# A change to a kernel

A Trainium2 kernel in raw Bass. Each change is traced through the code before it is run; then its result is given, and at the end why.

## The inputs

From the reference program:

~~~python
kernel_name = 'mk_vit_tower_d1_tok_img1024_r4_26cbeb'
~~~

The reference program's inputs, by name, type and shape:

~~~text
x: float32 [32, 3, 112, 112]
L0_tok_W: float32 [256, 768]
L0_tok_b: float32 [256]
L0_attn_w_attn: float32 [256, 768]
L0_attn_w_proj: float32 [256, 256]
L0_attn_lambda_q1: float32 [8]
L0_attn_lambda_q2: float32 [8]
L0_attn_lambda_k1: float32 [8]
L0_attn_lambda_k2: float32 [8]
L0_attn_gamma: float32 [16]
L0_ffn_Wg: float32 [16, 256]
L0_ffn_We_gate: float32 [16, 128, 256]
L0_ffn_We_up: float32 [16, 128, 256]
L0_ffn_We_down: float32 [16, 256, 128]
L0_ffn_Ws_gate: float32 [512, 256]
L0_ffn_Ws_up: float32 [512, 256]
L0_ffn_Ws_down: float32 [256, 512]
L0_ffn_Wsg: float32 [1, 256]
~~~

## The kernel

This version passes the check below. Parts that the changes do not touch are left out, as marked.

~~~python
from contextlib import ExitStack
import concourse.bass as bass
from concourse import mybir
F32 = mybir.dt.float32
F32R = mybir.dt.float32r
BF16 = mybir.dt.bfloat16
I32 = mybir.dt.int32
U32 = mybir.dt.uint32
ALU = mybir.AluOpType
ACT = mybir.ActivationFunctionType
AX = mybir.AxisListType
IMAGES, S, D, PIX = 32, 49, 256, 768
TOK = IMAGES * S
TT = 2 * S
NT = TOK // TT
WTP = 3
KP = PIX // 128
KD = D // 128
HP = 8
VW = 34
SLOT = 64
PARTS = 6
QPART = (0, 0, 1, 1, 0, 2)
KPART = (0, 1, 0, 1, 2, 0)
CHUNK = 4 * S
NCHUNK = TOK // CHUNK
E, TOPK, HID, SH_HID = 16, 2, 128, 512
BLK = 128
NBLK = (TOK * TOPK + E * (BLK - 1)) // BLK
YR = 8
SH = 8 * S
NSH = TOK // SH
SH1 = 2
SB = SH_HID // 128
EGU = E * KD * 2 * HID
WE = EGU + E * D
SGU = SB * KD * 2 * HID
WSH = SGU + SB * D
STG = 1024
EPS = 1e-5
LAMBDA_INIT = 0.8 - 0.6
BIG = -1e30
C_ID = 0
C_UP = C_ID + 128
C_ONE = C_UP + 128
C_SEL = C_ONE + 128
C_MASK = C_SEL + 128
C_RESET = C_MASK + S
C_IOTA = C_RESET + E * NT
C_BLK = C_IOTA + E
C_END = C_BLK + NBLK
def constants():
# ... lines 53 to 57 left out
    c[:, C_ONE:C_ONE + 128] = 1.0
    c[:S, C_SEL:C_SEL + 128] = p[:S, None] == (p[None, :] % SLOT)
    c[:S, C_MASK:C_MASK + S] = np.where(p[None, :S] > p[:S, None], BIG, 0.0)
    c[:, C_RESET:C_RESET + E * NT] = (np.arange(E * NT) % NT != 0)
# ... lines 62 to 64 left out
def build(nc, xt, wt, tb, wa, wp, gam, lam, wg, we, wsh, cst, out):
    ctx = ExitStack()
    with ctx:
        V, A, T, G, SP = nc.vector, nc.scalar, nc.tensor, nc.gpsimd, nc.sync
        def sem(name):
            return ctx.enter_context(nc.semaphore(name))
        def bc(ap, shape):
            return ap.broadcast_to(shape)
        slots_x = nc.dram_tensor("slots_x", (NBLK * BLK, D), F32, kind="Internal").ap()
        slots_y = nc.dram_tensor("slots_y", (NBLK * BLK, D), F32, kind="Internal").ap()
        h2_dram = nc.dram_tensor("h2_dram", (TOK, D), F32, kind="Internal").ap()
        acc_dram = nc.dram_tensor("acc_dram", (TOK, D), F32, kind="Internal").ap()
        def keep(name, shape, dt=F32):
            return ctx.enter_context(nc.sbuf_tensor(name, shape, dt))
# ... lines 79 to 91 left out
        early = ExitStack()
        def ea(name, shape, dt=F32):
            return early.enter_context(nc.sbuf_tensor(name, shape, dt))
        wa_h = ea("wa_h", [128, KD, 3 * D], F32R)
        wa_l = ea("wa_l", [128, KD, 3 * D], F32R)
        wpr = ea("wpr", [128, 2, D])
        wpg = ea("wpg", [128, 2, D])
        wp_h = ea("wp_h", [128, 2, D], F32R)
        wp_l = ea("wp_l", [128, 2, D], F32R)
        wg_sb = ea("wg_sb", [128, KD, E + 1])
        gam_sb = ea("gam_sb", [128, 1])
        lam_sb = ea("lam_sb", [128, 4, 8])
        lamt = ea("lamt", [128, 2, 8])
        lam2 = ea("lam2", [128, 2])
        laml = ea("laml", [128, 2])
        lamd = ea("lamd", [128, 1])
        neglam = ea("neglam", [128, 1])
        bias = ea("bias", [TT, D])
        h = ea("h", [TT, NT, D])
        hT_h = ea("hT_h", [128, KD, TOK], F32R)
        hT_l = ea("hT_l", [128, KD, TOK], F32R)
        vst = ea("vst", [TT, NT, HP, VW])
        vx = [ea(f"vx{n}", [TT, 2, HP * VW]) for n in range(4)]
        sel_bf = ea("sel_bf", [S, 128], BF16)
        mask_bf = ea("mask_bf", [S, 8, S], BF16)
        zero = ea("zero", [128, 1280])
        three = ea("three", [128, 2 * HP])
        first = ExitStack()
        def fa(name, shape, dt=F32):
            return first.enter_context(nc.sbuf_tensor(name, shape, dt))
        wraw = fa("wraw", [128, KP * D])
        wt_h = fa("wt_h", [128, KP, D], F32R)
        wt_l = fa("wt_l", [128, KP, D], F32R)
        war = fa("war", [128, KD, 3 * D])
        xr = [fa(f"xr{n}", [128, KP, TT]) for n in range(2)]
        x_h = [fa(f"x_h{n}", [128, KP, TT], F32R) for n in range(2)]
        x_l = [fa(f"x_l{n}", [128, KP, TT], F32R) for n in range(2)]
        st1 = [fa(f"st1{n}", [TT, 6]) for n in range(2)]
        mv1 = [fa(f"mv1{n}", [TT, 2]) for n in range(2)]
        ve1 = [fa(f"ve1{n}", [TT, 1]) for n in range(2)]
        ln1 = [fa(f"ln1{n}", [TT, 1]) for n in range(2)]
        y1 = [fa(f"y1{n}", [TT, 1]) for n in range(2)]
        yx1 = [fa(f"yx1{n}", [TT, 1]) for n in range(2)]
        yn1 = [fa(f"yn1{n}", [TT, 1]) for n in range(2)]
# ... lines 136 to 139 left out
        rest = [ea(f"rest{n}", [128, CHUNK]) for n in range(2)]
        Qs = [ea(f"Qs{n}", [112, 2 * HP, CHUNK], BF16) for n in range(2)]
        Ks = [ea(f"Ks{n}", [112, 2 * HP, CHUNK], BF16) for n in range(2)]
        smax = [ea(f"smax{n}", [128, 8]) for n in range(2)]
        Sm = [ea(f"Sm{n}", [128, 4, TT]) for n in range(2)]
        PT = [ea(f"PT{n}", [TT, 4, 128]) for n in range(2)]
        rz = ea("rz", [128, 8])
        on = ea("on", [128, 8, 16])
        att = [ea(f"att{n}", [128, 2, HP, 16]) for n in range(2)]
        sq = ea("sq", [128, 2 * HP, 16])
        ms = ea("ms", [128, 2 * HP])
        ms2 = ea("ms2", [128, 2 * HP])
        lnr = ea("lnr", [128, 2 * HP])
        r0 = ea("r0", [128, 2 * HP])
        nt1 = ea("nt1", [128, 2 * HP])
        nt2 = ea("nt2", [128, 2 * HP])
        nt3 = ea("nt3", [128, 2 * HP])
        rr = ea("rr", [128, 2 * HP])
        ao = ea("ao", [128, 2, HP, 16])
        aT_h = ea("aT_h", [128, 2, 2, S], F32R)
        aT_l = ea("aT_l", [128, 2, 2, S], F32R)
# ... lines 161 to 173 left out
        def la(name, shape, dt=F32):
            return ctx.enter_context(nc.sbuf_tensor(name, shape, dt))
# ... lines 176 to 186 left out
        def ma(name, shape, dt=F32):
            return middle.enter_context(nc.sbuf_tensor(name, shape, dt))
# ... lines 189 to 223 left out
        bank = [ctx.enter_context(nc.psum_tensor(f"bank{n}", [128, 512], F32)) for n in range(8)]
# ... lines 225 to 230 left out
        init_done = sem("init_done")
        pool_init = sem("pool_init")
        zeroed = sem("zeroed")
        wt_hi, wt_lo = sem("wt_hi"), sem("wt_lo")
# ... lines 235 to 245 left out
        scored, maxed, centred, turned, exped, weighed = (
            sem(n) for n in ("scored", "maxed", "centred", "turned", "exped", "weighed"))
        rz_done, on_done, att_done = sem("rz_done"), sem("on_done"), sem("att_done")
        sq_done, ms_done, ms2_done, ln_done, r0_done = (
            sem(n) for n in ("sq_done", "ms_done", "ms2_done", "ln_done", "r0_done"))
# ... lines 251 to 279 left out
        def need(eng, s, value):
            if isinstance(value, int) and value <= 0:
                return
            eng.wait_ge(s, value)
        NZ = NBLK * BLK // (128 * 5)
        assert NZ == NT // 2
        NW, NS = WE // STG, WSH // STG
        SPLITS, TILE_SPLITS = ((0,), (1,), (2,), (3,)), ((4,), (5,), (), ())
        assert NW == SH1 * 6
        COMBINE = {2: ((), (), (0,), (1,), (2,), (3,), (4,), (5,)), 3: ((), (6,), (7,), (8,), (9,), (10,), (11,), ())}
        assert SH1 == 2 and NSH == 4
        def pipeline(eng, steps, count, mod, lead, lag, begin=None):
            def turn(b, q):
                if begin and q == 0:
                    begin(b)
                for ahead, step in steps:
                    if isinstance(b, int) and not 0 <= b + ahead < count:
                        continue
                    step(b + ahead, (q + ahead) % mod)
# ... lines 299 to 305 left out
        def embedding(eng, steps):
            pipeline(eng, steps, NT, 2, 1, 3)
        def blocks(eng, steps, begin=None):
            pipeline(eng, steps, NBLK, 4, 1, 2, begin)
        POSTS = (("N", -3),), (("A", -2),), (("P", -2),), (("n", -2), ("G", -3), ("R", -1)), \
            (("N", -2),), (("A", -1),), (("P", -1),), (("n", -1), ("G", -2), ("R", 0))
        LAST_POSTS = (("N", -3),), (("A", -2),), (("P", -2),), (("R", -1), ("n", -2), ("G", -3)), \
            (("N", -2), ("A", -1)), (("P", -1),), (("n", -1), ("G", -2)), (("N", -1), ("G", -1))
        def attention(eng, *steps):
            def half(c, k, cc, last):
                for kind, *lag, step in steps:
                    if kind == "half":
# ... lines 318 to 330 left out
            def chunk(c, cc):
                for k in range(8):
                    half(c, k, cc, isinstance(c, int) and c >= NCHUNK - 1)
# ... lines 334 to 342 left out
        def _(sp):
            def row(value):
                return value if isinstance(value, int) else sp.snap(value)
            def load_x(i, b):
                r = row(i * 128)
                need(sp, x_lo, i - 1)
                need(sp, x_hi, i - 1)
                sp.dma_start(xr[b][:].rearrange("p k t -> p (k t)"), xt[bass.ds(r, 128), :]).then_inc(x_in[b], 16)
# ... lines 351 to 365 left out
            def load_vx(n, c):
                tile = row(2 * c + n // 2)
                free = row(8 * c - 6 + 2 * n)
                sp.wait_ge(v_kept, NT)
                need(sp, weighed, free)
                r = 49 * (n % 2)
                for j in range(2):
                    sp.dma_start(vx[n][49 * j:49 * j + 49, j, :],
                                 vst[r:r + 49, bass.ds(tile, 1), :, :].rearrange("p a b c -> p (a b c)")).then_inc(vx_in[n], 16)
            def stack(c, cc):
                free = row(8 * (c - 1))
                for m in range(4):
# ... lines 378 to 384 left out
                    for r, part in enumerate((QPART, KPART)[m // 2]):
                        at_row = SLOT * jj + 8 * r
                        sp.dma_start(dst[at_row:at_row + 8, :, :], parts[:, m, part, :]).then_inc(stacked[cc], 16)
            sp.wait_ge(init_done, 1)
            stack(0, 0)
            for n in range(4):
                load_vx(n, 0)
            def chunk(c, cc, last=False):
                if not last:
                    stack(c + 1, 1 - cc)
                for p in range(2):
                    if not (isinstance(c, int) and c == 0):
                        store_h2(2 * c - 2 + p, p)
                    if not last:
                        load_vx(2 * p, c + 1)
                        load_vx(2 * p + 1, c + 1)
            def store_h2(pair, b):
                r = row(pair * TT)
                sp.wait_ge(h2_done, pair + 1)
                sp.dma_start(h2_dram[bass.ds(r, TT), :], h2[b][:]).then_inc(h2_out[b], 16)
# ... lines 405 to 409 left out
            chunk(NCHUNK - 2, 0)
            chunk(NCHUNK - 1, 1, last=True)
            store_h2(NT - 2, 0)
            store_h2(NT - 1, 1)
# ... lines 414 to 417 left out
            def stage(n, b, weights):
                sp.dma_start(stg[b][:], weights[:, n * STG:(n + 1) * STG]).then_inc(stg_in[b], 16)
            def stage_expert(n):
                if n < 3:
                    sp.wait_ge(wsh_lo, n + 1)
                else:
                    sp.wait_ge(w_lo, n - 2)
                stage(n, n % 3, we)
            def load_h2r(t, b):
                r = row(t * TT)
                need(sp, sh_acc, t - 1)
                sp.dma_start(h2r[b][:], h2_dram[bass.ds(r, TT), :]).then_inc(h2_in[b], 16)
            def store_acc(t, b):
                r = row(t * TT)
                sp.wait_ge(sh_acc, t + 1)
                sp.dma_start(acc_dram[bass.ds(r, TT), :], acc[b][:]).then_inc(acc_out[b], 16)
# ... lines 434 to 447 left out
            def load_block(b, q):
                r = row(b * BLK)
                need(sp, b_turned, b - 3)
                sp.dma_start(bx[q][:], slots_x[bass.ds(r, BLK), :]).then_inc(bx_in[q], 16)
            def store_block(b, q):
                r = row(b * BLK)
                sp.wait_ge(b_ykept, b + 1)
                sp.dma_start(slots_y[bass.ds(r, BLK), :], by[q][:]).then_inc(by_out[q], 16)
# ... lines 456 to 467 left out
            def load_acc(t):
                sp.wait_ge(acc_out[t % 2], 16 * (t // 2 + 1))
                need(sp, part_sum, t - 3)
                sp.dma_start(bx[t % 4][0:TT, :], acc_dram[t * TT:(t + 1) * TT, :]).then_inc(acc_in[t % 4], 16)
            def store_out(t, par):
                sp.wait_ge(fin_done, t + 1)
                sp.dma_start(out[t * TT:(t + 1) * TT, :], fin[par][:]).then_inc(fin_out[par], 16)
            def combined(tiles):
                for t in tiles:
                    store_out(t, t % 2)
                    if t + 4 < 4 * (NSH - 1):
                        load_acc(t + 4)
            for t in range(4):
                load_acc(t)
            for c in range(SH1, NSH):
                last = c == NSH - 1
                for b in range(SB):
                    combined(COMBINE[c][b])
                for tt in range(4):
# ... lines 487 to 490 left out
                    combined(COMBINE[c][SB + tt])
                    if last and tt > 0:
                        load_acc(t - 1)
            load_acc(NT - 1)
            for t in range(4 * (NSH - 1), NT):
                store_out(t, t % 2)
            sp.wait_ge(fin_out[0], 16 * NT // 2)
            sp.wait_ge(fin_out[1], 16 * NT // 2)
        @block.gpsimd
        def _(pool):
            def split_lo(i, b):
                pool.wait_ge(x_hi, i + 1)
                need(pool, embedded, i - 1)
                G.tensor_tensor(x_l[b][:], xr[b][:], x_h[b][:].bitcast(F32), ALU.subtract).then_inc(x_lo, 1)
            split_lo(0, 0)
            split_lo(1, 1)
            with pool.Fori(1, NT // 2) as t:
                split_lo(2 * t, 0)
                split_lo(2 * t + 1, 1)
            G.memset(zero[:], 0.0).then_inc(pool_init, 1)
            G.memset(three[:], 3.0).then_inc(pool_init, 1)
            G.memset(woff[:], 0).then_inc(pool_init, 1)
            G.memset(vst[:, :, :, 32:VW], 1.0).then_inc(pool_init, 1)
            for n in range(4):
                G.memset(vx[n][:], 0.0).then_inc(pool_init, 1)
            zx = slots_x.rearrange("(n p r) d -> n p (r d)", p=128, r=5)
            def norm_tile(tile, b):
                pool.wait_ge(att_done, 4 * tile + 4)
                need(pool, ms_done, tile)
                a = att[b][:].rearrange("p i h d -> p (i h) d")
                G.tensor_tensor(sq[:], a, a, ALU.mult).then_inc(sq_done, 1)
                pool.wait_ge(r0_done, tile + 1)
                G.tensor_tensor(nt1[:], r0[:], r0[:], ALU.mult).then_inc(newton, 1)
                pool.wait_ge(newton, 4 * tile + 1)
                G.tensor_tensor(nt2[:], nt1[:], ms2[:], ALU.mult).then_inc(newton, 1)
                pool.wait_ge(newton, 4 * tile + 2)
                G.tensor_tensor(nt3[:], three[:], nt2[:], ALU.subtract).then_inc(newton, 1)
                pool.wait_ge(newton, 4 * tile + 3)
                G.tensor_tensor(rr[:], r0[:], nt3[:], ALU.mult).then_inc(newton, 1)
                pool.wait_ge(newton, 4 * tile + 4)
                need(pool, ao_turned, tile)
                G.tensor_tensor(ao[:].rearrange("p i h d -> p (i h) d"), a,
                                bc(rr[:].unsqueeze(2), [128, 2 * HP, 16]), ALU.mult).then_inc(ao_done, 1)
            pool.wait_ge(pool_init, 8)
            with pool.Fori(0, NZ) as t:
                G.dma_start(zx[bass.ds(t, 1)].rearrange("a p n -> (a p) n"), zero[:]).then_inc(zeroed, 16)
# ... lines 537 to 557 left out
        def _(act):
            A.preload_act_table_set("natural_log_exp_and_others")
            for n in range(WTP):
                k = slice(n * KP // WTP, (n + 1) * KP // WTP)
                if n == 0:
                    act.wait_ge(x_in[0], 16)
# ... lines 564 to 566 left out
            def split_x(i, b):
                if isinstance(i, int) and i == 0:
                    return
                act.wait_ge(x_in[b], 8 * i + 16 - 8 * b)
                need(act, embedded, i - 1)
                A.activation(x_h[b][:], xr[b][:], ACT.Copy).then_inc(x_hi, 1)
            def split_wa(i, b):
                if isinstance(i, int) and i == 2:
                    act.wait_ge(wa_in, 16)
                    A.activation(wa_h[:], war[:], ACT.Copy).then_inc(wa_hi, 1)
            def guess(i, b):
                act.wait_ge(h_var, i + 1)
                A.activation(ln1[b][:], ve1[b][:], ACT.Ln).then_inc(h_ln, 1)
                act.wait_ge(h_ln, i + 1)
                need(act, h_newton, 3 * i - 3)
                A.activation(y1[b][:], ln1[b][:], ACT.Exp, scale=-0.5).then_inc(h_guess, 1)
            def keep_hT(i, b):
                act.wait_ge(hn_turned, i + 1)
                A.activation(hT_h[:, :, bass.ds(i * TT, TT)],
                             bank[4 + b][:, 0:KD * TT].rearrange("p (k t) -> p k t", k=KD), ACT.Copy).then_inc(hT_hi, 1)
            embedding(act, [(1, split_x), (-1, guess), (-3, keep_hT), (0, split_wa)])
            act.wait_ge(lam_b, 1)
            A.activation(laml[:], lam2[:], ACT.Exp).then_inc(lam_c, 1)
            act.wait_ge(wp_g, 1)
            A.activation(wp_h[:], wpg[:], ACT.Copy).then_inc(wp_hi, 1)
            def part_0(c, m, cc):
                act.wait_ge(qk_made, 4 * c + m + 1)
                need(act, stacked[1 - cc], 192 * (c + cc))
                A.activation(parts[:, m, 0, :], bank[6 + m % 2][:, 0:CHUNK], ACT.Copy,
                             scale=0.125 if m < 2 else 1.0).then_inc(part0, 1)
            def part_1(c, m, cc):
                act.wait_ge(rest1, 4 * c + m + 1)
                A.activation(parts[:, m, 1, :], rest[m % 2][:], ACT.Copy).then_inc(part1, 1)
            for m in range(4):
                part_0(0, m, 0)
                part_1(0, m, 0)
            act.wait_ge(pool_init, 8)
            for i in range(NT):
                act.wait_ge(v_made, i + 1)
                A.activation(vst[:, i, :, 0:32], bank[4 + i % 2][0:TT, 0:D].rearrange("p (h n) -> p h n", h=HP),
                             ACT.Copy).then_inc(v_kept, 1)
            def exp_half(c, k, cc):
                u, b = 8 * c + k, k % 2
                act.wait_ge(turned, u + 1)
                need(act, weighed, u - 1)
                A.activation(PT[b][:].rearrange("p a t -> p (a t)"), bank[2 + b][0:TT, :], ACT.Exp).then_inc(exped, 1)
            def post(what, tile, b, c, k):
                if what == "R":
                    act.wait_ge(ms2_done, tile + 1)
                    A.activation(lnr[:], ms2[:], ACT.Ln).then_inc(ln_done, 1)
                    act.wait_ge(ln_done, tile + 1)
                    need(act, newton, 4 * tile)
                    A.activation(r0[:], lnr[:], ACT.Exp, scale=-0.5).then_inc(r0_done, 1)
                elif what == "A":
                    act.wait_ge(ao_turned, tile + 1)
                    need(act, projected, tile)
                    A.activation(aT_h[:], bank[6 + b][:, 0:256].rearrange("p (i j t) -> p j i t", i=2, j=2)[:, :, :, 0:S],
                                 ACT.Copy).then_inc(aT_hi, 1)
                elif what == "P":
                    act.wait_ge(ve2_done, tile + 1)
                    A.activation(ln2[:], ve2[:], ACT.Ln).then_inc(ln2_done, 1)
                    act.wait_ge(ln2_done, tile + 1)
                    need(act, newton2, 3 * tile)
                    A.activation(q0[:], ln2[:], ACT.Exp, scale=-0.5).then_inc(q0_done, 1)
                elif what == "N":
                    act.wait_ge(hn2_turned, tile + 1)
                    need(act, h2T_lo, tile)
                    need(act, gated, tile)
                    A.activation(h2T[:].rearrange("p k t -> p (k t)"), bank[6 + b][:, 0:KD * TT], ACT.Copy).then_inc(h2T_done, 1)
                    A.activation(hn2[:, bass.ds(tile, 1), :].rearrange("p a n -> p (a n)"), hn2w[b][:], ACT.Copy).then_inc(hn2_kept, 1)
                    act.wait_ge(h2T_done, tile + 1)
                    A.activation(hn2T_h[:, :, bass.ds(tile * TT, TT)], h2T[:], ACT.Copy).then_inc(h2T_hi, 1)
                elif what == "G":
                    act.wait_ge(gated, tile + 1)
                    A.activation(logits[:, bass.ds(tile, 1), :].rearrange("p a n -> p (a n)"),
                                 bank[7 - b][0:TT, 0:E + 1], ACT.Copy).then_inc(logit_done, 1)
# ... lines 643 to 649 left out
            def split_expert(n):
                act.wait_ge(stg_in[n % 3], 32 + 16 * (n // 3))
                A.activation(we_h[:, n * STG:(n + 1) * STG], stg[n % 3][:], ACT.Copy).then_inc(w_hi, 1)
# ... lines 653 to 666 left out
            for c in range(SH1):
                shared_chunk(c, True)
            def block_hi(b, q):
                par = q % 2
                act.wait_ge(b_turned, b + 1)
                need(act, b_gu, b - 1)
                A.activation(bxT_h[par][:].rearrange("p k t -> p (k t)"), bank[par][:, 0:D], ACT.Copy).then_inc(b_hi, 1)
            def block_silu(b, q):
                par = q % 2
                act.wait_ge(b_gu, b + 1)
                need(act, b_h, b - 1)
                A.activation(bsg[par][:], bank[2 + par][:, 0:HID], ACT.Silu).then_inc(b_silu, 1)
            def block_hhi(b, q):
                par = q % 2
                act.wait_ge(b_hturned, b + 1)
                need(act, b_y, b - 1)
                A.activation(bhT_h[par][:], bank[4 + par][:, 0:BLK], ACT.Copy).then_inc(b_hhi, 1)
            def block_keep(b, q):
                act.wait_ge(b_y, b + 1)
                need(act, by_out[q], 4 * b - 4 * q)
                A.activation(by[q][:], bank[6 + q % 2][:, 0:D], ACT.Copy).then_inc(b_ykept, 1)
# ... lines 688 to 691 left out
        def _(dve):
            for n in range(WTP):
                k = slice(n * KP // WTP, (n + 1) * KP // WTP)
                dve.wait_ge(wt_hi, n + 1)
                V.tensor_tensor(wt_l[:, k], wraw[:].rearrange("p (k n) -> p k n", k=KP)[:, k],
                                wt_h[:, k].bitcast(F32), ALU.subtract).then_inc(wt_lo, 1)
            dve.wait_ge(small_in, 64)
            def h_of(i):
                return h[:, bass.ds(i, 1), :].rearrange("p a n -> p (a n)")
            def embed_out(i, b):
                dve.wait_ge(embedded, i + 1)
                V.tensor_tensor(h_of(i), bank[6 + b][0:TT, 0:D], bias[:], ALU.add).then_inc(h_done, 1)
            def stats(i, b):
                dve.wait_ge(small_in, 64)
                dve.wait_ge(h_done, i + 1)
                V.bn_stats(st1[b][:], h_of(i)).then_inc(h_stats, 1)
            def aggregate(i, b):
                dve.wait_ge(small_in, 64)
                dve.wait_ge(h_stats, i + 1)
                V.bn_aggr(mv1[b][:], st1[b][:]).then_inc(h_aggr, 1)
            def variance(i, b):
                dve.wait_ge(h_aggr, i + 1)
                V.tensor_scalar(ve1[b][:], mv1[b][:, 1:2], EPS, None, ALU.add).then_inc(h_var, 1)
            def newton_a(i, b):
                dve.wait_ge(h_guess, i + 1)
                V.scalar_tensor_tensor(yx1[b][:], y1[b][:], ve1[b][:], y1[b][:], ALU.mult, ALU.mult).then_inc(h_newton, 1)
            def newton_b(i, b):
                dve.wait_ge(h_newton, 3 * i + 1)
                V.tensor_scalar(yn1[b][:], yx1[b][:], -0.5, 1.5, ALU.mult, ALU.add).then_inc(h_newton, 1)
            def newton_c(i, b):
                dve.wait_ge(h_newton, 3 * i + 2)
                V.tensor_tensor(rs1[b][:], y1[b][:], yn1[b][:], ALU.mult).then_inc(h_newton, 1)
            def norm(i, b):
                dve.wait_ge(h_newton, 3 * i + 3)
                need(dve, hn_turned, i - 1)
                V.tensor_scalar(hn[b][:], h_of(i), mv1[b][:, 0:1], rs1[b][:], ALU.subtract, ALU.mult).then_inc(hn_done, 1)
            def keep_lo(i, b):
                dve.wait_ge(hT_hi, i + 1)
                V.tensor_tensor(hT_l[:, :, bass.ds(i * TT, TT)],
                                bank[4 + b][:, 0:KD * TT].rearrange("p (k t) -> p k t", k=KD),
                                hT_h[:, :, bass.ds(i * TT, TT)].bitcast(F32), ALU.subtract).then_inc(hT_lo, 1)
            def split_wa(i, b):
                if isinstance(i, int) and i == 2:
                    dve.wait_ge(wa_hi, 1)
                    V.tensor_tensor(wa_l[:], war[:], wa_h[:].bitcast(F32), ALU.subtract).then_inc(wa_lo, 1)
# ... lines 737 to 743 left out
            dve.wait_ge(lam_d, 1)
            V.tensor_scalar(neglam[:], lamd[:], -LAMBDA_INIT, None, ALU.add).then_inc(lam_e, 1)
            dve.wait_ge(wp_in, 16)
            V.tensor_scalar(wpg[:], wpr[:], gam_sb[:], (1.0 - LAMBDA_INIT) / 2, ALU.mult, ALU.mult).then_inc(wp_g, 1)
            dve.wait_ge(cst_in, 16)
            V.tensor_copy(sel_bf[:], cs[0:S, C_SEL:C_SEL + 128]).then_inc(init_done, 1)
            V.tensor_copy(mask_bf[:], bc(cs[0:S, C_MASK:C_MASK + S].unsqueeze(1), [S, 8, S])).then_inc(init_done, 1)
            V.tensor_copy(one_bf[:], cs[:, C_ONE:C_ONE + 128]).then_inc(init_done, 1)
            V.tensor_copy(up_bf[:], cs[:, C_UP:C_UP + 128]).then_inc(init_done, 1)
            dve.wait_ge(wp_hi, 1)
            V.tensor_tensor(wp_l[:], wpg[:], wp_h[:].bitcast(F32), ALU.subtract).then_inc(wp_lo, 1)
            def qk_rest(c, m, cc):
                dve.wait_ge(part0, 4 * c + m + 1)
                V.scalar_tensor_tensor(rest[m % 2][:], bank[6 + m % 2][:, 0:CHUNK], 0.125 if m < 2 else 1.0, parts[:, m, 0, :],
                                       ALU.mult, ALU.subtract).then_inc(rest1, 1)
            def part_2(c, m, cc):
                dve.wait_ge(part1, 4 * c + m + 1)
                V.tensor_tensor(parts[:, m, 2, :], rest[m % 2][:], parts[:, m, 1, :], ALU.subtract).then_inc(part2, 1)
            for m in range(4):
                qk_rest(0, m, 0)
                part_2(0, m, 0)
            dve.wait_ge(lam_e, 1)
            def halves(c, k):
                return 8 * c + k, k % 2, bank[k % 2][:, 0:8 * S].rearrange("p (m s) -> p m s", m=8)
            def row_max(c, k, cc):
                u, b, s3 = halves(c, k)
                dve.wait_ge(scored, u + 1)
                V.tensor_reduce(smax[b][:], s3, AX.X, ALU.max).then_inc(maxed, 1)
            def centre(c, k, cc):
                u, b, s3 = halves(c, k)
                dve.wait_ge(maxed, u + 1)
                need(dve, turned, u - 1)
                V.tensor_tensor(Sm[b][:].rearrange("p m (j s) -> p (m j) s", j=2), s3,
                                bc(smax[b][:].unsqueeze(2), [128, 8, S]), ALU.subtract).then_inc(centred, 1)
            def products(b):
                return bank[4 + b][:, 0:4 * 2 * VW].rearrange("p (m n) -> p m n", n=VW)
            def row_sums(c, k, cc):
                u, b = 8 * c + k, k % 2
                dve.wait_ge(weighed, u + 1)
                V.reciprocal(rz[:], products(b)[:, :, 32]).then_inc(rz_done, 1)
            def normalise(c, k, cc):
                u, b = 8 * c + k, k % 2
                dve.wait_ge(rz_done, u + 1)
                for jj in range(2):
                    r = slice(SLOT * jj, SLOT * jj + SLOT)
                    V.tensor_tensor(on[r, :, :], products(b)[r, :, 16 * jj:16 * jj + 16],
                                    bc(rz[r, :].unsqueeze(2), [SLOT, 8, 16]), ALU.mult).then_inc(on_done, 1)
            def difference(c, k, cc):
                u, b, tile, tb_, img = 8 * c + k, k % 2, 2 * c + k // 4, k // 4, k // 2 % 2
                dve.wait_ge(on_done, 2 * u + 2)
                o4 = on[:].rearrange("p (m j) d -> p m j d", j=2)
                need(dve, ao_done, tile - 1)
                V.scalar_tensor_tensor(att[tb_][:, img, 4 * b:4 * b + 4, :], o4[:, :, 1, :], neglam[:, 0:1], o4[:, :, 0, :],
                                       ALU.mult, ALU.add).then_inc(att_done, 1)
            def post(what, tile, b, c, k):
                if what == "R":
                    dve.wait_ge(sq_done, tile + 1)
                    V.tensor_reduce(ms[:], sq[:], AX.X, ALU.add).then_inc(ms_done, 1)
                    dve.wait_ge(ms_done, tile + 1)
                    V.tensor_scalar(ms2[:], ms[:], 1.0 / 16.0, EPS, ALU.mult, ALU.add).then_inc(ms2_done, 1)
                elif what == "A":
                    dve.wait_ge(aT_hi, tile + 1)
                    V.tensor_tensor(aT_l[:], bank[6 + b][:, 0:256].rearrange("p (i j t) -> p j i t", i=2, j=2)[:, :, :, 0:S],
                                    aT_h[:].bitcast(F32), ALU.subtract).then_inc(aT_lo, 1)
                elif what == "P":
                    dve.wait_ge(projected, tile + 1)
                    need(dve, h2_out[b], 8 * tile - 8 * b)
                    V.tensor_tensor(h2[b][:], bank[7 - b][0:TT, 0:D], h_of(tile), ALU.add).then_inc(h2_done, 1)
                    dve.wait_ge(h2_done, tile + 1)
                    V.bn_stats(st2[:], h2[b][:]).then_inc(st2_done, 1)
                    dve.wait_ge(small_in, 64)
                    dve.wait_ge(st2_done, tile + 1)
                    V.bn_aggr(mv2[:], st2[:]).then_inc(mv2_done, 1)
                    dve.wait_ge(mv2_done, tile + 1)
                    V.tensor_scalar(ve2[:], mv2[:, 1:2], EPS, None, ALU.add).then_inc(ve2_done, 1)
                elif what == "n":
                    dve.wait_ge(q0_done, tile + 1)
                    V.scalar_tensor_tensor(q1[:], q0[:], ve2[:], q0[:], ALU.mult, ALU.mult).then_inc(newton2, 1)
                    dve.wait_ge(newton2, 3 * tile + 1)
                    V.tensor_scalar(q2[:], q1[:], -0.5, 1.5, ALU.mult, ALU.add).then_inc(newton2, 1)
                    dve.wait_ge(newton2, 3 * tile + 2)
                    V.tensor_tensor(rs2[:], q0[:], q2[:], ALU.mult).then_inc(newton2, 1)
                    dve.wait_ge(newton2, 3 * tile + 3)
                    need(dve, hn2_turned, tile - 1)
                    need(dve, hn2_kept, tile - 1)
                    V.tensor_scalar(hn2w[b][:], h2[b][:], mv2[:, 0:1], rs2[:],
                                    ALU.subtract, ALU.mult).then_inc(hn2_done, 1)
                elif what == "N":
                    dve.wait_ge(h2T_hi, tile + 1)
                    tok = bass.ds(tile * TT, TT)
                    V.tensor_tensor(hn2T_l[:, :, tok], h2T[:], hn2T_h[:, :, tok].bitcast(F32), ALU.subtract).then_inc(h2T_lo, 1)
# ... lines 835 to 841 left out
            def link(ins):
                done[0] += 1
                ins.then_inc(routing, 1)
                dve.wait_ge(routing, done[0])
# ... lines 846 to 856 left out
            for k in range(TOPK):
                link(V.tensor_tensor(oh[:, k], bc(iota.unsqueeze(2), [TT, E, NT]), bc(ixf[:, k:k + 1, :], [TT, E, NT]), ALU.is_equal))
            V.tensor_tensor(both[:], oh[:, 0], oh[:, 1], ALU.add).then_inc(chosen, 1)
            dve.wait_ge(counted, 1)
# ... lines 861 to 868 left out
            link(V.tensor_tensor(slotf[:].rearrange("p e i -> p (e i)"), bank[6][0:TT, 0:E * NT], excl[:].rearrange("p e i -> p (e i)"), ALU.add))
            link(V.scalar_tensor_tensor(slot2[:], bc(base[:].unsqueeze(2), [TT, E, NT]), float(BLK), slotf[:], ALU.mult, ALU.add))
            for k in range(TOPK):
                link(V.tensor_tensor(slotf[:], oh[:, k], slot2[:], ALU.mult))
                link(V.tensor_reduce(slotr[:, k], slotf[:].rearrange("p e i -> p i e"), AX.X, ALU.add))
            V.tensor_copy(slot_u[:], slotr[:]).then_inc(slots_known, 1)
            link(V.tensor_tensor(ecmp[:], bc(cumb[0:1, :].unsqueeze(1), [1, NBLK, E]),
                                 bc(cs[0:1, C_BLK:C_BLK + NBLK].unsqueeze(2), [1, NBLK, E]), ALU.is_le))
            link(V.tensor_reduce(esum[:], ecmp[:], AX.X, ALU.add))
            link(V.tensor_scalar(eid[:].rearrange("p a b -> p (a b)"), esum[:], float(E - 1), None, ALU.min))
# ... lines 879 to 883 left out
            link(V.tensor_scalar(ed1[:], ed[:], 1.0, None, ALU.add))
            link(V.reciprocal(w1[:], ed1[:]))
            V.tensor_tensor(w2[:], w1[:], ed[:], ALU.mult).then_inc(weights_known, 1)
            link(V.tensor_scalar(ez1[:], ez[:], 1.0, None, ALU.add))
            V.reciprocal(sig[:], ez1[:]).then_inc(weights_known, 1)
            def split_expert(n):
                dve.wait_ge(w_hi, n + 1)
                V.tensor_tensor(we_l[:, n * STG:(n + 1) * STG], stg[n % 3][:], we_h[:, n * STG:(n + 1) * STG].bitcast(F32),
                                ALU.subtract).then_inc(w_lo, 1)
# ... lines 893 to 919 left out
            for c in range(SH1):
                shared_chunk(c, True)
            def block_lo(b, q):
                par = q % 2
                dve.wait_ge(b_hi, b + 1)
                V.tensor_tensor(bxT_l[par][:].rearrange("p k t -> p (k t)"), bank[par][:, 0:D],
                                bxT_h[par][:].rearrange("p k t -> p (k t)").bitcast(F32), ALU.subtract).then_inc(b_lo, 1)
            def block_h(b, q):
                par = q % 2
                dve.wait_ge(b_silu, b + 1)
                need(dve, b_hturned, b - 1)
                V.tensor_tensor(bh[par][:], bsg[par][:], bank[2 + par][:, HID:2 * HID], ALU.mult).then_inc(b_h, 1)
            def block_hlo(b, q):
                par = q % 2
                dve.wait_ge(b_hhi, b + 1)
                V.tensor_tensor(bhT_l[par][:], bank[4 + par][:, 0:BLK], bhT_h[par][:].bitcast(F32), ALU.subtract).then_inc(b_hlo, 1)
            blocks(dve, [(1, block_lo), (0, block_h), (-1, block_hlo)])
            def combine(t):
                par, y = t % 2, TOPK * (t % YR)
                dve.wait_ge(acc_in[t % 4], 16 * (t // 4 + 1))
                dve.wait_ge(y_in[t % YR], 32 * (t // YR + 1))
                need(dve, fin_done, t - 1)
                V.scalar_tensor_tensor(psum1[par][:], hn2[:, y, :], w1[:, t:t + 1], bx[t % 4][0:TT, :], ALU.mult, ALU.add).then_inc(part_sum, 1)
                dve.wait_ge(part_sum, t + 1)
                need(dve, fin_out[par], 16 * (t // 2))
                V.scalar_tensor_tensor(fin[par][:], hn2[:, y + 1, :], w2[:, t:t + 1], psum1[par][:], ALU.mult, ALU.add).then_inc(fin_done, 1)
# ... lines 946 to 950 left out
        def _(pe):
            def product(out, pairs):
                n = 3 * len(pairs)
                for m, (lh, ll, rh, rl) in enumerate(pairs):
                    for q, (a, b) in enumerate(((lh, rh), (lh, rl), (ll, rh))):
                        last = T.matmul(out, a, b, start=(3 * m + q == 0), stop=(3 * m + q == n - 1))
                return last
            def embed(i, b):
                pe.wait_ge(x_lo, i + 1)
                need(pe, h_done, i - 1)
                for k in range(KP):
                    if isinstance(i, int) and i == 0 and k % (KP // WTP) == 0:
                        pe.wait_ge(wt_lo, k // (KP // WTP) + 1)
                    xh, xl, wh, wl = x_h[b][:, k, :], x_l[b][:, k, :], wt_h[:, k, :], wt_l[:, k, :]
                    for q, (lhs, rhs) in enumerate(((xh, wh), (xh, wl), (xl, wh))):
                        last = T.matmul(bank[6 + b][0:TT, 0:D], lhs, rhs, start=(k == 0 and q == 0), stop=(k == KP - 1 and q == 2))
                last.then_inc(embedded, 1)
            def turn_hn(i, b):
                pe.wait_ge(cst_in, 16)
                pe.wait_ge(hn_done, i + 1)
                need(pe, hT_lo, i - 1)
                for k in range(KD):
                    last = T.transpose(bank[4 + b][:, k * TT:(k + 1) * TT], hn[b][:, k * 128:(k + 1) * 128], ident[0:TT, 0:TT])
                last.then_inc(hn_turned, 1)
            embedding(pe, [(0, embed), (-2, turn_hn)])
            pe.wait_ge(wa_lo, 1)
            pe.wait_ge(hT_lo, NT)
            def qk(c, m, cc):
                need(pe, rest1, 4 * c + m - 1)
                need(pe, (h2_done, h2T_done, aT_lo, h2_done)[m], 2 * c + (-4, -4, -3, -3)[m])
                tok = bass.ds(c * CHUNK, CHUNK)
                w = slice(m * 128, (m + 1) * 128)
                product(bank[6 + m % 2][:, 0:CHUNK], [(wa_h[:, k, w], wa_l[:, k, w], hT_h[:, k, tok], hT_l[:, k, tok])
                                                      for k in range(KD)]).then_inc(qk_made, 1)
            for m in range(4):
                qk(0, m, 0)
            for i in range(NT):
                need(pe, v_kept, i - 1)
                tok = slice(i * TT, (i + 1) * TT)
                product(bank[4 + i % 2][0:TT, 0:D], [(hT_h[:, k, tok], hT_l[:, k, tok], wa_h[:, k, 2 * D:], wa_l[:, k, 2 * D:])
                                                     for k in range(KD)]).then_inc(v_made, 1)
# ... lines 992 to 995 left out
            def scores(c, k, cc):
                u, b, n = 8 * c + k, k % 2, k // 2
                pe.wait_ge(stacked[cc], 192 * c - 192 * cc + 384)
                need(pe, centred, u - 1)
                T.matmul(bank[b][:, 0:8 * S], sel_bf[:], mask_bf[:].rearrange("p m s -> p (m s)"), start=True, stop=False, skip_group_check=True)
                for m in range(8):
                    for jj in range(2):
                        r = slice(SLOT * jj, SLOT * jj + 8 * PARTS)
                        q = 8 * b + m
                        last = T.matmul(bank[b][SLOT * jj:SLOT * jj + S, m * S:(m + 1) * S], Qs[cc][r, q, n * S:(n + 1) * S],
                                        Ks[cc][r, q, n * S:(n + 1) * S], start=False, stop=(m == 7), skip_group_check=True)
                last.then_inc(scored, 1)
            def turn(c, k, cc):
                u, b = 8 * c + k, k % 2
                pe.wait_ge(centred, u + 1)
                need(pe, exped, u - 1)
                for m in range(4):
                    last = T.transpose(bank[2 + b][0:TT, m * 128:(m + 1) * 128], Sm[b][:, m, :], ident)
                last.then_inc(turned, 1)
            def weigh(c, k, cc):
                u, b, n = 8 * c + k, k % 2, k // 2
                pe.wait_ge(exped, u + 1)
                pe.wait_ge(vx_in[n], 32 * c + 32)
                need(pe, on_done, 2 * (u - 1))
                for m in range(4):
                    h0 = (4 * b + m) * VW
                    last = T.matmul(bank[4 + b][:, m * 2 * VW:(m + 1) * 2 * VW].rearrange("p (j n) -> p j n", j=2), PT[b][:, m, :],
                                    vx[n][:, :, h0:h0 + VW], start=True, stop=True)
                last.then_inc(weighed, 1)
            def post(what, tile, b, c, k):
                made = 4 * (c + 1) + min(k, 4) if not isinstance(c, int) else min(4 * (c + 1) + min(k, 4), 4 * NCHUNK)
                if what == "A":
                    pe.wait_ge(ao_done, tile + 1)
                    pe.wait_ge(rest1, made)
                    need(pe, h2_done, tile)
                    for i in range(2):
                        end = T.transpose(bank[6 + b][:, i * 128:(i + 1) * 128], ao[:, i, :, :].rearrange("p h d -> p (h d)"), ident)
                    end.then_inc(ao_turned, 1)
                elif what == "P":
                    pe.wait_ge(aT_lo, tile + 1)
                    pe.wait_ge(rest1, made)
                    need(pe, h2T_done, tile)
                    product(bank[7 - b][0:TT, 0:D], [(aT_h[:, j].rearrange("p i t -> p (i t)"), aT_l[:, j].rearrange("p i t -> p (i t)"), wp_h[:, j, :], wp_l[:, j, :])
                                                     for j in range(2)]).then_inc(projected, 1)
                elif what == "N":
                    pe.wait_ge(hn2_done, tile + 1)
                    need(pe, logit_done, tile)
                    for k_ in range(KD):
                        end = T.transpose(bank[6 + b][:, k_ * TT:(k_ + 1) * TT], hn2w[b][:, k_ * 128:(k_ + 1) * 128], ident[0:TT, 0:TT])
                    end.then_inc(hn2_turned, 1)
                elif what == "G":
                    pe.wait_ge(h2T_done, tile + 1)
                    pe.wait_ge(aT_lo, min(tile + 2, NT) if isinstance(tile, int) else tile + 2)
                    if b == 1:
                        pe.wait_ge(rest1, made)
                        pe.wait_ge(h2_done, tile + 1)
                    for k_ in range(KD):
                        end = T.matmul(bank[7 - b][0:TT, 0:E + 1], h2T[:, k_, :], wg_sb[:, k_, :], start=(k_ == 0), stop=(k_ == KD - 1))
                    end.then_inc(gated, 1)
            attention(pe, ("half", 0, scores), ("qk", 0, qk), ("half", 1, turn), ("post", post), ("half", 2, weigh))
            pe.wait_ge(chosen, 1)
            rhs = both[:].rearrange("p e i -> p (e i)")
            T.matmul(bank[6][0:TT, 0:E * NT], up_bf[0:TT, 0:TT], rhs, start=True, stop=True)
            T.matmul(bank[7][0:TT, 0:E * NT], one_bf[0:TT, 0:TT], rhs, start=True, stop=True).then_inc(counted, 1)
            pe.wait_ge(wsh_lo, NS)
            def shared_chunk(c):
                tok = slice(c * SH, (c + 1) * SH)
                for b in range(SB):
                    for half_, (s_, free) in enumerate(((sh_g, sh_silu), (sh_u, sh_h))):
                        need(pe, free, SB * c + max(b - 1, 0))
                        cols = [slice((b * KD + k) * 2 * HID + half_ * HID, (b * KD + k) * 2 * HID + (half_ + 1) * HID) for k in range(KD)]
                        product(bank[(2 * b + half_) % 4][:, 0:SH], [(wsh_h[:, cols[k]], wsh_l[:, cols[k]], hn2T_h[:, k, tok], hn2T_l[:, k, tok])
                                                                     for k in range(KD)]).then_inc(s_, 1)
# ... lines 1069 to 1081 left out
            def block_turn(b, q):
                par = q % 2
                pe.wait_ge(bx_in[q], 4 * b + 16 - 4 * q)
                need(pe, b_lo, b - 1)
                for k in range(KD):
                    last = T.transpose(bank[par][:, k * BLK:(k + 1) * BLK], bx[q][:, k * 128:(k + 1) * 128], ident)
                last.then_inc(b_turned, 1)
            offsets = [T.alloc_register(f"offset{n}") for n in range(8)]
            at = [None] * 8
            def expert_weights(b):
                T.load(offsets, woff[:].rearrange("p a n -> p (a n)")[0:1, bass.ds(2 * b, 8)])
                for n in range(8):
                    low, high = (0, (E - 1) * KD * 2 * HID) if n < 4 else (0, EGU + (E - 1) * D)
                    at[n] = T.snap(offsets[n], min_val=low, max_val=high)
            def block_gu(b, q):
                par = q % 2
                e = at[q]
                pe.wait_ge(b_lo, b + 1)
                need(pe, b_h, b - 1)
                product(bank[2 + par][:, 0:2 * HID], [(bxT_h[par][:, k, :], bxT_l[par][:, k, :],
                                                       we_h[:, bass.ds(e + k * 2 * HID, 2 * HID)],
                                                       we_l[:, bass.ds(e + k * 2 * HID, 2 * HID)])
                                                      for k in range(KD)]).then_inc(b_gu, 1)
            def block_hturn(b, q):
                par = q % 2
                pe.wait_ge(b_h, b + 1)
                need(pe, b_hlo, b - 1)
                T.transpose(bank[4 + par][:, 0:BLK], bh[par][:], ident).then_inc(b_hturned, 1)
            def block_down(b, q):
                par = q % 2
                e = at[4 + (q + 2) % 4]
                pe.wait_ge(b_hlo, b + 1)
                need(pe, b_ykept, b - 1)
                product(bank[6 + par][:, 0:D], [(bhT_h[par][:], bhT_l[par][:], we_h[:, bass.ds(e, D)],
                                                 we_l[:, bass.ds(e, D)])]).then_inc(b_y, 1)
# ... lines 1117 to 1120 left out
def kernel(**inputs):
# ... lines 1122 to 1126 left out
    P_, G_ = 16, 7
    x = a["x"].reshape(IMAGES, 3, G_, P_, G_, P_).transpose(1, 3, 5, 0, 2, 4).reshape(KP, 128, NT, TT)
    wq, wk, wv = (a["L0_attn_w_attn"][:, n * D:(n + 1) * D] for n in range(3))
    turned = [w.reshape(D, HP, 2, 2, 8).transpose(0, 2, 4, 1, 3).reshape(D, D) for w in (wq, wk)]
    wa = np.concatenate(turned + [wv], axis=1)
    gu = np.concatenate([a["L0_ffn_We_gate"], a["L0_ffn_We_up"]], axis=1)
    sgu = np.concatenate([a["L0_ffn_Ws_gate"].reshape(SB, HID, D), a["L0_ffn_Ws_up"].reshape(SB, HID, D)], axis=1)
    def gate_up(w):
        return w.reshape(w.shape[0], 2 * HID, KD, 128).transpose(3, 0, 2, 1).reshape(128, -1)
    arrays = {
# ... lines 1137 to 1139 left out
        "wa": wa.reshape(KD, 128, 3 * D).transpose(1, 0, 2),
        "wp": a["L0_attn_w_proj"].reshape(HP, 2, 16, D).transpose(0, 2, 1, 3).reshape(128, 2, D),
        "gam": np.tile(a["L0_attn_gamma"], HP).reshape(128, 1),
        "lam": np.stack([a["L0_attn_lambda_" + n] for n in ("q1", "q2", "k1", "k2")]).reshape(1, 4, 8),
# ... lines 1144 to 1150 left out
    aps = [nc.dram_tensor(k, v.shape, mb.dt.from_np(v.dtype), kind="ExternalInput").ap() for k, v in arrays.items()]
    aps.append(nc.dram_tensor("out", (TOK, D), F32, kind="ExternalOutput").ap())
# ... lines 1153 to 1156 left out
~~~

## The check

Each version is built for the chip and then run in the instruction-level simulator with its race detector on. The run must end, and the outputs must be finite and agree with the reference within bounds. A version can fail by a data race, a semaphore race, a deadlock, NaN or inf, wrong values, a read of memory that it has not written, or a refusal by the build. The simulator fills memory that was never written with NaN and refuses most reads of bytes that still belong to an earlier tile.

## Change 1, to the kernel above

~~~diff
--- before.py
+++ after.py
@@ -793,7 +793,7 @@
                 dve.wait_ge(on_done, 2 * u + 2)
                 o4 = on[:].rearrange("p (m j) d -> p m j d", j=2)
                 need(dve, ao_done, tile - 1)
-                V.scalar_tensor_tensor(att[tb_][:, img, 4 * b:4 * b + 4, :], o4[:, :, 1, :], neglam[:, 0:1], o4[:, :, 0, :],
+                V.scalar_tensor_tensor(att[tb_][64:128, img, 4 * b:4 * b + 4, :], o4[64:128, :, 1, :], neglam[64:128, 0:1], o4[0:64, :, 0, :],
                                        ALU.mult, ALU.add).then_inc(att_done, 1)
             def post(what, tile, b, c, k):
                 if what == "R":
~~~

### Trace

1. The diff has one hunk, in `difference` on the Vector engine. Output `att[tb_][:, img, ...]` becomes `att[tb_][64:128, ...]`. The first tensor `o4[:, :, 1, :]` becomes `o4[64:128, :, 1, :]`, the pointer scalar becomes `neglam[64:128, 0:1]`, and the second tensor `o4[:, :, 0, :]` becomes `o4[0:64, :, 0, :]`. Buffers touched: `att0`/`att1`, `on`, `neglam`. Semaphores `on_done`, `ao_done` and `att_done` keep their waits and increments.

2. Shapes. `on` is [128, 8, 16]; `o4` is p, 4, 2, 16. Each input is [64, 4, 16], the scalar [64, 1], the output `att[tb_][64:128, img, 4*b:4*b+4, :]` [64, 4, 16]. The counts agree, and no slice goes out of bounds.

3. What do the partitions mean? `normalise` writes `on[r, :, :]` for `r = slice(SLOT * jj, SLOT * jj + SLOT)` from columns `16 * jj:16 * jj + 16` of the products. So partitions 0–63 hold jj = 0 and partitions 64–127 hold jj = 1, two different heads. The axis split by `p (m j) d` is the pair of maps being subtracted. The old line subtracted within one partition; the new one combines map 1 of jj = 1 with map 0 of jj = 0, which belong to different heads.

4. Are the waits still right? At c = 0, k = 0: u = 0, `dve.wait_ge(on_done, 2)` covers both `normalise` instructions, and `need(dve, ao_done, -1)` is skipped. At c = 3, k = 5: u = 29, tile = 7, it waits for `on_done` 60 and `ao_done` 6. At the last half, c = 7, k = 7: u = 63, `on_done` 128, tile 15, `ao_done` 14. Each call adds one to `att_done`, so `att_done` reaches 64 = 4 * 15 + 4. The semaphores count as before, so no deadlock follows from them. Both halves of `on` are read behind the wait, so no new race appears there.

5. Is each operand legal for its engine? `on` comes from `ea`, hence `nc.sbuf_tensor`, and so does `neglam`. The instruction is therefore a Vector `scalar_tensor_tensor` with two SBUF tensor inputs, one starting at partition 64 and one at partition 0, plus an SBUF pointer scalar starting at 64. The Trainium skill's VectorE page states that the compiler back end compares the start partitions of the SBUF inputs, pointer scalar included, of `scalar_tensor_tensor` among others, and refuses the instruction with NCC_IBIR297 when they differ. Here 64 and 0 differ. The exemption for a pointer scalar in PSUM does not apply, because `neglam` is in SBUF. No schedule changes this: the slice bounds are constants in the text.

6. Could a hardware allowance save it? The same page models such an instruction, with inputs in quadrants 2 and 0, as one that can hang with a later Vector instruction. That reinforces the refusal rather than lifting it.

7. Some other uses of the operation in the kernel: `newton_a` and step "n" read whole tiles from partition 0, and `combine` reads slices from partition 0. `qk_rest` has one PSUM input and one SBUF input from partition 0. The changed line is the mismatched one among these.

8. Suppose the build let it through. Who writes `att[tb_][0:64]`? The printed writer of `att` is `difference`, now limited to 64:128. `norm_tile` computes `G.tensor_tensor(sq[:], a, a, ALU.mult)` with `a` covering all 128 partitions, after `att_done` reaches 4. Partitions 0–63 would never have been written by any printed line, so the simulator's NaN would be read on tile 0 and carried through `sq`, `ms`, `ao` and the projection. Whether an omitted line initialises `att` cannot be seen; even then the values of step 3 would be wrong. Parts of attention, half and pipeline are left out and do not bear on operand legality.

9. Weighing: the start-partition mismatch is certain and is met while building, before any instruction runs. The unwritten half of `att` and the mixing of heads would come only at run time. The forecast is that the build refuses the `scalar_tensor_tensor` whose SBUF inputs start at partitions 64 and 0.

Verdict before the run: the build refuses it (chance of passing: 2 in 100).

### Result

The version read memory that it had not written, or went out of bounds.

~~~text
RuntimeError: Attempt to read data for sbuf tensor att0 (id: 88) accessed memory that's potentially conflicting with
  - rs10 (line 121, 
~~~

## Why change 1 failed

Another version passed the same check. Against the failing version (the hunks that bear on the fault; 5 others are left out):

~~~diff
--- before.py
+++ after.py
@@ -780,20 +780,17 @@
             def row_sums(c, k, cc):
                 u, b = 8 * c + k, k % 2
                 dve.wait_ge(weighed, u + 1)
-                V.reciprocal(rz[:], products(b)[:, :, 32]).then_inc(rz_done, 1)
+                V.reciprocal(rz[:], products(b)[:, :, 16]).then_inc(rz_done, 1)
             def normalise(c, k, cc):
                 u, b = 8 * c + k, k % 2
                 dve.wait_ge(rz_done, u + 1)
-                for jj in range(2):
-                    r = slice(SLOT * jj, SLOT * jj + SLOT)
-                    V.tensor_tensor(on[r, :, :], products(b)[r, :, 16 * jj:16 * jj + 16],
-                                    bc(rz[r, :].unsqueeze(2), [SLOT, 8, 16]), ALU.mult).then_inc(on_done, 1)
+                V.tensor_tensor(on[:], products(b)[:, :, 0:16], bc(rz[:].unsqueeze(2), [128, 8, 16]), ALU.mult).then_inc(on_done, 1)
             def difference(c, k, cc):
                 u, b, tile, tb_, img = 8 * c + k, k % 2, 2 * c + k // 4, k // 4, k // 2 % 2
-                dve.wait_ge(on_done, 2 * u + 2)
+                dve.wait_ge(on_done, u + 1)
                 o4 = on[:].rearrange("p (m j) d -> p m j d", j=2)
                 need(dve, ao_done, tile - 1)
-                V.scalar_tensor_tensor(att[tb_][64:128, img, 4 * b:4 * b + 4, :], o4[64:128, :, 1, :], neglam[64:128, 0:1], o4[0:64, :, 0, :],
+                V.scalar_tensor_tensor(att[tb_][:, img, 4 * b:4 * b + 4, :], o4[:, :, 1, :], neglam[:, 0:1], o4[:, :, 0, :],
                                        ALU.mult, ALU.add).then_inc(att_done, 1)
             def post(what, tile, b, c, k):
                 if what == "R":
~~~

The deciding rule comes from the message and the check: most reads of bytes the new tile has not written, still belonging to an earlier tile, are refused. The change narrows the only printed writer of `att0` to `att[tb_][64:128, ...]`, so partitions 0–63 are never written by a printed line. The first four halves (k = 0 to 3, `tb_` = 0) still raise `att_done` to 4. That releases `norm_tile(0, 0)`, whose `a = att[b][:]...` spans all 128 partitions in `G.tensor_tensor(sq[:], a, a, ALU.mult)`. This is likely the refused read; the message names `att0` and the conflicting tile `rs10`, not the reading instruction. `newton_c` writes `rs1[b]`, so `rs10` is likely an embedding tensor whose space `att0` reuses; its declaration is left out.

In the printed hunk the repair restores `att[tb_][:, img, ...]` with all operands on the full partitions. That cures the fault: all 128 partitions are written before the increment. The other printed lines rearrange the products and the count of `on_done`, and leave the range of partitions written to `att` alone.

A chip would be harmed as well: by the code, the normalisation would take stale bytes on half the partitions, and the changed operands also mixed jj = 1 with jj = 0. The VectorE page adds a back-end refusal and a possible hang for inputs in different quadrants; neither was seen in this run.

The trace in hindsight. Step 5 went wrong in its weight, and step 9 ranked on it: "the compiler back end compares the start partitions ... and refuses the instruction with NCC_IBIR297". It assumed that this check runs here at build time. The message shows a read refused during execution, so the version was built and simulated; the message does not contradict the page, but it shows that this check's build did not make that refusal.

Step 8 had the real cause in hand: the printed writer covers 64:128 and `norm_tile` reads all of `att`. It was placed second, and it named NaN and a spread through `sq` as the outcome. The task's own text says that most reads of reused bytes are refused. `ExitStack` allocation with `early` and `first`, and `rest`, `att` and others declared after the `first` tensors, made an earlier tile's bytes a live possibility. Steps 2 to 4 recount correctly. The mixing of heads in step 3 is a real second fault; the passing version lacks it, since it combines the two maps on the same partitions.

To carry over. When a change narrows the partition slice of a write, compare the printed reads of that tensor with the new range; most full-tile reads of bytes left unwritten fail here as reads of an earlier tile's memory where the space is reused. A refusal that a page ascribes to the compiler back end does not show that this check's build makes it.
